# A change to a kernel

A Trainium2 kernel in raw Bass. Each change is traced through the code before it is run; then its result is given, and at the end why.

## The inputs

From the reference program:

~~~python
kernel_name = 'mk_vit_tower_d1_tok_img768_r4_7ef2d5'
~~~

The reference program's inputs, by name, type and shape:

~~~text
x: float32 [64, 224, 224, 3]
L0_tok_W: float32 [768, 192]
L0_tok_b: float32 [192]
L0_attn_W_A: float32 [192, 12]
L0_attn_W_V: float32 [192, 192]
L0_attn_W_proj: float32 [192, 192]
L0_attn_b_proj: float32 [192]
L0_ffn_slot_params: float32 [192, 8, 4]
L0_ffn_scale: float32 []
L0_ffn_W_down: float32 [8, 192, 24]
L0_ffn_b_down: float32 [8, 24]
L0_ffn_W_up: float32 [8, 24, 192]
L0_ffn_b_up: float32 [8, 192]
~~~

## The kernel

This version passes the check below. Parts that the changes do not touch are left out, as marked.

~~~python
import numpy as np
from contextlib import ExitStack
import concourse.bass as bass
from concourse import mybir
from concourse.alu_op_type import AluOpType as ALU
F32 = mybir.dt.float32
F32R = mybir.dt.float32r
ACT = mybir.ActivationFunctionType
AX = mybir.AxisListType
IMAGES, SIDE, PATCH, COLORS = 64, 224, 16, 3
GRID = SIDE // PATCH
TOK = GRID * GRID
HALF = TOK // 2
QTR = HALF // 2
DIM = 192
CH = DIM // 2
PIX = PATCH * COLORS
PDIM = PATCH * PIX
KQ = PDIM // 128
HEADS = 12
HD = DIM // HEADS
GI = 8
GROUPS = IMAGES // GI
GROWS = GI * GRID
QI = 4
NE, NP = 8, 4
SLOTS = NE * NP
HID = DIM // 8
J_ACT = 4
J_VEC = GRID - J_ACT
LN_EPS, L2_EPS = 1e-5, 1e-6
def tables():
    j = np.arange(HALF)[:, None]
    k_even, k_odd = 2 * np.arange(QTR), 2 * np.arange(QTR) + 1
    def cos_sin(tokens, cos_k, sin_k):
        w = 2 * np.pi / TOK
        return np.cos(w * tokens * cos_k), np.sin(w * tokens * sin_k)
    k = np.concatenate([k_even, k_odd])
    even_c, even_s = cos_sin(j, k_even[None], k_even[None])
    even_s[:, 0] = (-1.0) ** j[:, 0]
    odd_c, odd_s = cos_sin(j, k_odd[None], k_odd[None])
    forward = np.stack([np.concatenate([even_c, even_s], 1), np.concatenate([odd_c, odd_s], 1)], 1)
    t = np.arange(TOK)
    inv_c, inv_s = cos_sin(t[None], k[:, None], k[:, None])
    weight = np.where(k == 0, 1.0, 2.0)[:, None] / TOK
    inv_c, inv_s = inv_c * weight, inv_s * weight
    inv_s[0] = (-1.0) ** t / TOK
    inverse = np.stack([inv_c, inv_s], 1)
    all_c, all_s = cos_sin(t[:, None], k[None], k[None])
    own_s = all_c.copy()
    own_s[:, 0] = (-1.0) ** t
    heads = np.stack([all_c, own_s, -all_s], 1) / TOK
    heads = heads.reshape(2, HALF, 3, HALF).transpose(1, 0, 2, 3)
    mask = np.zeros((128, 2, NE, NP))
    one = np.zeros((128, 1))
    for n in range(NE):
        mask[32 * (n % 4):32 * (n % 4) + HID + 1, n // 4, n, :] = 1.0
        one[32 * (n % 4) + HID] = 1.0
    out = {"ident": np.eye(128), "forward": forward, "inverse": inverse, "heads": heads,
           "mask": mask.reshape(128, 2, SLOTS), "one": one}
    return {n: np.ascontiguousarray(a, dtype=np.float32) for n, a in out.items()}
def build(nc, x, tok_W, tok_b, W_A, W_V, W_proj, b_proj, slot_params, scale, W_down, b_down, W_up,
          b_up, t_ident, t_forward, t_inverse, t_heads, t_mask, t_one, out):
    ctx = ExitStack()
    with ctx:
        def sb(name, shape, dtype=F32):
            return ctx.enter_context(nc.sbuf_tensor(name, shape, dtype))
        def sb_parts(name, shape):
            return [sb(name + part, shape, F32R) for part in ("_hi", "_lo")]
        def sem(name):
            return ctx.enter_context(nc.semaphore(name))
        ident = sb("ident", [128, 128])
        fwd = sb("fwd", [HALF, 2, HALF])
        inv = sb("inv", [HALF, 2, TOK])
        headb = sb("headb", [HALF, 2, 3, HALF])
        mask = sb("mask", [128, 2, SLOTS])
        one = sb("one", [128, 1])
        w_tok = sb("w_tok", [128, KQ, DIM])
        b_tok = sb("b_tok", [GROWS, DIM])
        w_a = sb("w_a", [CH, 2, 32])
        w_v = sb("w_v", [CH, 2, DIM])
        w_p = sb("w_p", [CH + 1, 2, DIM])
        w_v_parts = sb_parts("w_v", [CH, 2, DIM])
        w_p_parts = sb_parts("w_p", [CH + 1, 2, DIM])
        inv_parts = sb_parts("inv", [HALF, 2, TOK])
        slots = sb("slots", [CH, 2, SLOTS])
        slots_sq = sb("slots_sq", [CH, 2, SLOTS])
        slot_norm = sb("slot_norm", [CH, 4, 2, NP])
        slots_n = sb("slots_n", [CH, 2, SLOTS])
        scale_c = sb("scale_c", [CH, 1])
        halves = sb("halves", [128, 2, 2, QI])
        neg_halves = sb("neg_halves", [128, 2, QI])
        w_dn = sb("w_dn", [CH, 2, NE, 32])
        w_up = sb("w_up", [128, 2, DIM])
        b_dn = sb("b_dn", [128, 2])
        x_raw = [sb(f"x_raw{i}", [GROWS, PATCH, GRID // 2 * PIX]) for i in range(2)]
        x_pat = [sb(f"x_pat{i}", [GROWS, PDIM]) for i in range(2)]
        x_t = [sb(f"x_t{i}", [128, KQ, GROWS]) for i in range(2)]
        h_rows = sb("h_rows", [GROWS, GRID, DIM])
        h = sb("h", [HALF, 2, GI, DIM])
        h1_rows = sb("h1_rows", [GROWS, 2 * GI * DIM])
        h1 = h1_rows[0:HALF, :].rearrange("p (c b d) -> p c b d", c=2, b=GI)
        first_rows = h1_rows[:, 0:GRID * DIM].rearrange("p (j d) -> p j d", d=DIM)
        st = sb("st", [HALF, 2, QI, 6])
        sm = sb("sm", [HALF, 5, 2, QI])
        xln = [sb(f"xln{i}", [HALF, 2, DIM]) for i in range(QI)]
        sumdif = [sb(f"sumdif{i}", [HALF, 2, DIM]) for i in range(QI)]
        spec = [sb(f"spec{i}", [CH, 2, TOK]) for i in range(QI)]
        spec_parts = [sb_parts(f"spec{i}", [CH, 2, TOK]) for i in range(QI)]
        zh = sb("zh", [128, TOK])
        zh_t = sb("zh_t", [HALF, 2, 128])
        z_e = sb("z_e", [128, TOK])
        z_n = sb("z_n", [128, TOK])
        z_m = sb("z_m", [128, 3])
        z_t = sb("z_t", [HALF, 2, 128])
        coef = sb("coef", [HALF, 4, QI, HEADS])
        v_own = [sb(f"v_own{i}", [HALF, 2, DIM]) for i in range(2)]
        v_cross = [sb(f"v_cross{i}", [HALF, 2, DIM]) for i in range(2)]
        u_spec = [sb(f"u_spec{i}", [HALF, 2, DIM]) for i in range(2)]
        u_parts = [sb_parts(f"u_spec{i}", [HALF, 2, DIM]) for i in range(2)]
        mix_parts = [sb_parts(f"mix_t{i}", [CH + 1, 2, TOK]) for i in range(2)]
        st2 = sb("st2", [HALF, 2, QI, 6])
        sm2 = sb("sm2", [HALF, 8, 2, QI])
        xn = sb("xn", [HALF, QI, 2, DIM])
        xn_t = [sb(f"xn_t{i}", [CH, 2, TOK]) for i in range(2)]
        lg = sb("lg", [128, TOK])
        d_e = sb("d_e", [128, TOK])
        d_m = sb("d_m", [128, 3])
        d_t = sb("d_t", [HALF, 2, 128])
        c_s = sb("c_s", [HALF, 2 * QI, SLOTS])
        c_e = sb("c_e", [HALF, 2 * QI, SLOTS])
        c_n = sb("c_n", [HALF, 2 * QI, SLOTS])
        c_m = sb("c_m", [HALF, 3, 2 * QI])
        c_t = sb("c_t", [128, 2, HALF])
        xs = sb("xs", [128, DIM])
        xs_t = sb("xs_t", [CH, 2, QI, NE, NP])
        hid = sb("hid", [128, 2, QI * NP])
        hid1 = sb("hid1", [128, 2, QI * NP])
        hid_blk = sb("hid_blk", [128, 2, QI, NE, NP])
        y_blk = sb("y_blk", [128, 2, DIM])
        o_sb = [sb(f"o_sb{i}", [HALF, 2, QI, DIM]) for i in range(2)]
        bank = [ctx.enter_context(nc.psum_tensor(f"bank{i}", [128, 512], F32)) for i in range(8)]
        TR, HB, P, F = bank[0], bank[1], bank[2:6], bank[6:8]
        s_embed = sem("s_embed")
        s_const = sem("s_const")
        s_zero = sem("s_zero")
        s_pool = sem("s_pool")
        s_ready = sem("s_ready")
        s_x = [sem(f"s_x{i}") for i in range(2)]
        s_x_first = sem("s_x_first")
        s_pat_a = sem("s_pat_a")
        s_pat_v = sem("s_pat_v")
        s_tr = sem("s_tr")
        s_xt = sem("s_xt")
        s_tok = sem("s_tok")
        s_rows = sem("s_rows")
        s_h = [sem(f"s_hq{i}") for i in range(2)]
        s_var = sem("s_var")
        s_rstd = sem("s_rstd")
        s_xln = sem("s_xln")
        s_sd = sem("s_sd")
        s_A = sem("s_A")
        s_spec = sem("s_spec")
        s_spec_lo = sem("s_spec_lo")
        s_parts = sem("s_parts")
        s_u_hi = sem("s_u_hi")
        s_u_lo = sem("s_u_lo")
        s_mix_lo = sem("s_mix_lo")
        s_zp = sem("s_zp")
        s_za = sem("s_za")
        s_zv = sem("s_zv")
        s_B = sem("s_B")
        s_v = sem("s_v")
        s_u = sem("s_u")
        s_E = sem("s_E")
        s_mix = sem("s_mix")
        s_D = sem("s_D")
        s_h1 = sem("s_h1")
        s_var2 = sem("s_var2")
        s_root = sem("s_root")
        s_xn = sem("s_xn")
        s_X = sem("s_X")
        s_xnt = sem("s_xnt")
        s_L = sem("s_L")
        s_lmax = sem("s_lmax")
        s_la = sem("s_la")
        s_LT = sem("s_LT")
        s_DT = sem("s_DT")
        s_dt = sem("s_dt")
        s_csub = sem("s_csub")
        s_cexp = sem("s_cexp")
        s_cn = sem("s_cn")
        s_CT = sem("s_CT")
        s_ct = sem("s_ct")
        s_XS = sem("s_XS")
        s_xs = sem("s_xs")
        s_XST = sem("s_XST")
        s_xst = sem("s_xst")
        s_DN = sem("s_DN")
        s_gelu = sem("s_gelu")
        s_blk = sem("s_blk")
        s_UP = sem("s_UP")
        s_yb = sem("s_yb")
        s_Y = sem("s_Y")
        s_o = sem("s_o")
        s_out = [sem(f"s_out{i}") for i in range(2)]
        s_vn = sem("s_vn")
        s_vh = sem("s_vh")
        s_vf = sem("s_vf")
        x_v = x.rearrange("b (i r) (s w) c -> s (b i) r (w c)", r=PATCH, s=2)
        out_v = out.rearrange("(q b) (c p) d -> q p c b d", b=QI, p=HALF)
        first = [
            (ident[:, :], t_ident), (w_tok[:, :, :], tok_W.rearrange("(q p) e -> p q e", p=128)),
            (b_tok[:, :], tok_b.rearrange("(o e) -> o e", o=1).to_broadcast([GROWS, DIM])),
        ]
        consts = [
            (fwd[:, :, :], t_forward), (inv[:, :, :], t_inverse),
            (headb[:, :, :, :], t_heads), (mask[:, :, :], t_mask), (one[:, :], t_one),
            (w_v[:, :, :], W_V.rearrange("(s p) e -> p s e", p=CH)),
            (w_p[0:CH, :, :], W_proj.rearrange("(s p) e -> p s e", p=CH)),
            (w_p[CH:CH + 1, 1, :], b_proj.rearrange("(o e) -> o e", o=1)),
            (slots[:, :, :], slot_params.rearrange("(s p) n m -> p s (n m)", p=CH)),
            (scale_c[:, :], scale.to_broadcast([CH, 1])),
        ]
        padded = [(w_a[:, :, 0:HEADS], W_A.rearrange("(s p) e -> p s e", p=CH))]
        for s in range(2):
            padded.append((w_dn[:, s, :, 0:HID], W_down[:, s * CH:(s + 1) * CH, :].rearrange("n p m -> p n m")))
        for n in range(NE):
            at = 32 * (n % 4)
            padded.append((w_up[at:at + HID, n // 4, :], W_up[n]))
            padded.append((w_up[at + HID:at + HID + 1, n // 4, :], b_up[n:n + 1, :]))
            padded.append((b_dn[at:at + HID, n // 4:n // 4 + 1], b_down[n:n + 1, :].rearrange("o m -> m o")))
        N_CONST = 16 * (len(consts) + len(padded))
        block = ctx.enter_context(nc.Block())
        @block.sync
        def _(sp):
            def held(*values):
                return [v if isinstance(v, int) else sp.snap(v) for v in values]
# ... lines 239 to 242 left out
                def load_x(s):
                    sp.wait_ge(s_pat_v, (x_out0, x_out1)[s])
                    sp.dma_start(x_raw[s][:, :, :], x_v[s, bass.ds(x_row, GROWS)]).then_inc(s_x[s], 16)
                def store(quad, outputs, q):
                    sp.wait_ge(s_o, outputs)
                    for c in range(2):
                        sp.dma_start(out_v[bass.ds(quad, 1), :, c].rearrange("o p b d -> (o p) b d"),
                                     o_sb[q][:, c, :, :]).then_inc(s_out[q], 16)
# ... lines 251 to 263 left out
            def move_h(q, src=h_rows):
                for b in range(q * QI, q * QI + QI):
                    for c in range(2):
                        r0 = b * GRID + c * (GRID // 2)
                        sp.dma_start(h[:, c, b, :], src[r0:r0 + GRID // 2, :, :]).then_inc(s_h[q], 16)
# ... lines 269 to 307 left out
            nc.gpsimd.memset(mix_parts[1][0][CH:CH + 1, :, :].bitcast(F32), 1.0).then_inc(s_zero, 1)
            def halves_sums(g, q):
                quad = 2 * g + q
                pool.wait_ge(s_var, quad + 1)
                nc.gpsimd.tensor_tensor(sm[:, 1, :, :], sm[:, 3, :, :], neg_halves[0:HALF, :, :],
                                        ALU.pow).then_inc(s_rstd, 1)
                for i in range(QI):
                    pool.wait_ge(s_xln, quad * QI + i + 1)
                    if not isinstance(quad, int) or quad > 0:
                        pool.wait_ge(s_A, quad * QI + i - 3)
                    a = xln[i]
                    nc.gpsimd.tensor_tensor(sumdif[i][:, 0, :], a[:, 0, :], a[:, 1, :], ALU.add)
                    nc.gpsimd.tensor_tensor(sumdif[i][:, 1, :], a[:, 0, :], a[:, 1, :],
                                            ALU.subtract).then_inc(s_sd, 1)
            def roots(quad):
                pool.wait_ge(s_var2, quad + 1)
                nc.gpsimd.tensor_tensor(sm2[:, 5:7, :, :], sm2[:, 2:4, :, :], halves[0:HALF, :, :, :],
                                        ALU.pow).then_inc(s_root, 1)
            def spectra_low(quad):
                for i in range(QI):
                    b = quad * QI + i
                    pool.wait_ge(s_spec, b + 1)
                    if not isinstance(quad, int) or quad > 0:
                        pool.wait_ge(s_B, b - 3)
                    hi, lo = spec_parts[i]
                    nc.gpsimd.tensor_tensor(lo[:, :, :], spec[i][:, :, :], hi[:, :, :].bitcast(F32),
                                            ALU.subtract).then_inc(s_spec_lo, 1)
            def spectra_sums(quad):
                for i in range(QI):
                    b = quad * QI + i
                    pool.wait_ge(s_v, b + 1)
                    if i >= 2 or not isinstance(quad, int) or quad > 0:
                        pool.wait_ge(s_u_lo, b - 1)
                    nc.gpsimd.tensor_tensor(u_spec[i % 2][:, :, :], v_own[i % 2][:, :, :], v_cross[i % 2][:, :, :],
                                            ALU.add).then_inc(s_u, 1)
            def group(g, before, after):
                if before:
                    roots(2 * g - 1)
                spectra_low(2 * g)
                halves_sums(g, 1)
                spectra_sums(2 * g)
                roots(2 * g)
                spectra_low(2 * g + 1)
                spectra_sums(2 * g + 1)
                if after:
                    halves_sums(g + 1, 0)
            halves_sums(0, 0)
            pool.wait_ge(s_zero, 1)
            pool.wait_ge(s_ready, 2)
            nc.gpsimd.tensor_tensor(slot_norm[:, 1], slot_norm[:, 0], halves[0:CH, 0, :, :], ALU.pow).then_inc(s_ready, 1)
            group(0, False, True)
            with pool.Fori(1, GROUPS - 1) as g:
                group(g, True, True)
            group(GROUPS - 1, True, False)
            roots(2 * GROUPS - 1)
        @block.scalar
        def _(act):
            def x_evac(g, j, halves=(0, 1), start=False):
                n = g * GRID + j
                for i in halves:
                    if i == 0 and (j >= 2 or not isinstance(g, int) or g > 0):
                        act.wait_ge(s_tok, n - 1)
                    act.wait_ge(s_tr, 2 * n + i + 1)
                    src = (TR, F[0])[i] if start else TR
                    nc.scalar.copy(x_t[j % 2][:, 3 * i:3 * i + 3, :],
                                   src[:, 0:3 * GROWS].rearrange("p (q m) -> p q m", q=3)).then_inc(s_xt, 1)
            def patches(g, j):
                if isinstance(g, int) and g == 0:
                    act.wait_ge((s_x_first, s_x[0])[j // 2], 16)
                elif j == 0:
                    act.wait_ge(s_x[0], 16 * g + 16)
                nc.scalar.copy(x_pat[j % 2][:, :].rearrange("p (r c) -> p r c", r=PATCH),
                               x_raw[0][:, :, j * PIX:(j + 1) * PIX]).then_inc(s_pat_a, 1)
            def two_halves(bk, parts, n):
                return bk[0:parts, 0:2 * n].rearrange("p (c k) -> p c k", c=2)
            def spectra(quad, i):
                act.wait_ge(s_A, quad * QI + i + 1)
                src = P[i % 2][0:CH, 0:2 * TOK].rearrange("p (s k) -> p s k", s=2)
                nc.scalar.copy(spec[i][:, :, :], src)
                nc.scalar.copy(spec_parts[i][0][:, :, :], src).then_inc(s_spec, 1)
            def head_step(quad, step):
                act.wait_ge(s_zp, quad * 5 + step + 1)
                if step == 0:
                    nc.scalar.copy(zh[:, :], P[0][:, 0:TOK]).then_inc(s_za, 1)
                elif step == 1:
                    nc.scalar.copy(zh_t[:, :, :], two_halves(P[1], HALF, 128)).then_inc(s_za, 1)
                elif step == 2:
                    act.wait_ge(s_zv, quad * 2 + 1)
                    nc.scalar.activation(z_e[:, :], P[0][:, 0:TOK], ACT.Exp, bias=z_m[:, 0:1],
                                         accum_out=z_m[:, 1:2]).then_inc(s_za, 1)
                elif step == 3:
                    nc.scalar.copy(z_t[:, :, :], two_halves(P[1], HALF, 128)).then_inc(s_za, 1)
                else:
                    c = P[0][0:HALF, 0:3 * QI * HEADS].rearrange("p (k b h) -> p k b h", k=3, b=QI)
                    nc.scalar.copy(coef[:, 0:3, :, :], c)
                    nc.scalar.mul(coef[:, 3, :, :], c[:, 2], -1.0).then_inc(s_za, 1)
            def u_high(quad, i):
                b = quad * QI + i
                act.wait_ge(s_u, b + 1)
                if i >= 2 or not isinstance(quad, int) or quad > 0:
                    act.wait_ge(s_E, b - 1)
                nc.scalar.copy(u_parts[i % 2][0][:, :, :], u_spec[i % 2][:, :, :]).then_inc(s_u_hi, 1)
            def mixed(quad, i):
                b = quad * QI + i
                act.wait_ge(s_E, b + 1)
                if i >= 2 or not isinstance(quad, int) or quad > 0:
                    act.wait_ge(s_D, b - 1)
                nc.scalar.copy(mix_parts[i % 2][0][0:CH, :, :], two_halves(P[2], CH, TOK)).then_inc(s_mix, 1)
            def xn_evac(quad, i):
                act.wait_ge(s_X, quad * QI + i + 1)
                nc.scalar.copy(xn_t[i % 2][:, :, :], two_halves(F[i % 2], CH, TOK)).then_inc(s_xnt, 1)
            def logits_copy(quad):
                act.wait_ge(s_L, quad + 1)
                nc.scalar.copy(lg[:, :], P[3][:, 0:TOK]).then_inc(s_la, 1)
            def dispatch_exp(quad):
                act.wait_ge(s_lmax, quad + 1)
                nc.scalar.activation(d_e[:, :], P[3][:, 0:TOK], ACT.Exp, bias=d_m[:, 0:1],
                                     accum_out=d_m[:, 1:2]).then_inc(s_la, 1)
            def dispatch_evac(quad):
                act.wait_ge(s_DT, quad + 1)
                nc.scalar.copy(d_t[:, :, :], two_halves(F[1], HALF, 128)).then_inc(s_dt, 1)
            def combine_exp(quad):
                act.wait_ge(s_csub, quad + 1)
                nc.scalar.activation(c_e[:, :, :], c_s[:, :, :], ACT.Exp).then_inc(s_cexp, 1)
            def combine_evac(quad):
                act.wait_ge(s_CT, quad + 1)
                nc.scalar.copy(c_t[:, :, :], two_halves(F[0], 128, HALF)).then_inc(s_ct, 1)
            def slots_evac(quad):
                act.wait_ge(s_XST, quad + 1)
                nc.scalar.copy(xs_t[:, :, :, :, :].rearrange("p s b n m -> p s (b n m)"),
                               two_halves(P[3], CH, 128)).then_inc(s_xst, 1)
            def gelu(quad):
                act.wait_ge(s_DN, quad + 1)
                for i in range(2):
                    last = nc.scalar.activation(hid[:, i, :], F[1][:, i * QI * NP:(i + 1) * QI * NP], ACT.Gelu,
                                                bias=b_dn[:, i:i + 1])
                last.then_inc(s_gelu, 1)
            def y_evac(quad):
                act.wait_ge(s_UP, quad + 1)
                for b in range(QI):
                    at = slice(32 * b, 32 * b + 32)
                    last = nc.scalar.copy(y_blk[at, b % 2, :], F[1][at, 0:DIM])
                last.then_inc(s_yb, 1)
            def step(g, q, tok, att=True, ffn=True, early=0):
                quad, behind = 2 * g + q, 2 * g + q - 1
                def done(slot):
                    return slot < early
                def embed(slot, halves=(0, 1), early=False):
                    j = (0, 9)[q] + slot
                    if done(slot) and not early:
                        return
                    if tok and j < GRID:
                        x_evac(g + 1, j, halves)
                        if j + 2 < J_ACT and 1 in halves:
                            patches(g + 1, j + 2)
                def at(f, *a):
                    if att:
                        f(quad, *a)
                def ex(f, *a):
                    if ffn:
                        f(behind, *a)
                if q == 0 and tok:
                    patches(g + 1, 0)
                    patches(g + 1, 1)
                for slot in range(early):
                    embed(slot, early=True)
                at(spectra, 0)
                at(spectra, 1)
                embed(0, (0,))
                at(spectra, 2)
                embed(0, (1,))
                at(spectra, 3)
                embed(1)
                at(head_step, 0)
                ex(xn_evac, 0)
                ex(xn_evac, 1)
                embed(2, (0,))
                ex(xn_evac, 2)
                embed(2, (1,))
                ex(xn_evac, 3)
                at(head_step, 1)
                ex(logits_copy)
                embed(3)
                ex(dispatch_exp)
                at(head_step, 2)
                embed(4)
                ex(combine_exp)
                ex(dispatch_evac)
                at(head_step, 3)
                embed(5)
                at(head_step, 4)
                ex(combine_evac)
                ex(slots_evac)
                ex(gelu)
                embed(6, (0,))
                at(u_high, 0)
                embed(6, (1,))
                at(u_high, 1)
                at(mixed, 0)
                ex(y_evac)
                at(u_high, 2)
                at(mixed, 1)
                if q == 0:
                    embed(7)
                at(mixed, 2)
                at(u_high, 3)
                if q == 0:
                    embed(8)
                at(mixed, 3)
            for j in range(2):
                patches(0, j)
            for j in range(GRID):
                x_evac(0, j, start=True)
                if j + 2 < J_ACT:
                    patches(0, j + 2)
            act.wait_ge(s_const, N_CONST)
            step(0, 0, True, ffn=False, early=5)
            step(0, 1, True)
            with act.Fori(1, GROUPS - 1) as g:
                step(g, 0, True)
                step(g, 1, True)
# ... lines 529 to 532 left out
        def _(dve):
            LINKS = {"norm": (s_vn, 3), "heads": (s_vh, 1), "experts": (s_vf, 11)}
            linked = {}
            def link(ins, quad, part):
                own, each = LINKS[part]
                linked[part] = linked.get(part, 0) % each + 1
                ins.then_inc(own, 1)
                dve.wait_ge(own, quad * each + linked[part])
            def patches(g, j):
                n = g * GRID + j
                s, w = j // 7, j % 7
                if j in (J_ACT, 7):
                    dve.wait_ge(s_x[s], 16 * g + 16)
                dve.wait_ge(s_tr, 2 * n - 2)
                nc.vector.tensor_copy(x_pat[j % 2][:, :].rearrange("p (r c) -> p r c", r=PATCH),
                                      x_raw[s][:, :, w * PIX:(w + 1) * PIX]).then_inc(s_pat_v, 1)
            def rows(g, j, start=False):
                dve.wait_ge(s_tok, g * GRID + j + 1)
                if j == 0 and (not isinstance(g, int) or g > 1):
                    dve.wait_ge(s_h[0], 128 * g)
                    dve.wait_ge(s_h[1], 128 * g)
                src = (HB, F[1])[j % 2] if start else HB
                dst = first_rows if start else h_rows
                nc.vector.tensor_tensor(dst[:, j, :], src[0:GROWS, 0:DIM], b_tok[:, :],
                                        ALU.add).then_inc(s_rows, 1)
            def moments(stats, m, quad, part):
                me, mo = stats[:, :, :, 1], stats[:, :, :, 4]
                nc.vector.tensor_tensor(m[:, 0, :, :], me, mo, ALU.add)
                nc.vector.tensor_tensor(m[:, 4, :, :], me, mo, ALU.subtract)
                link(nc.vector.tensor_tensor(m[:, 2, :, :], stats[:, :, :, 2], stats[:, :, :, 5], ALU.add), quad, part)
                nc.vector.tensor_scalar(m[:, 0, :, :], m[:, 0, :, :], 0.5, None, ALU.mult)
                nc.vector.tensor_scalar(m[:, 2, :, :], m[:, 2, :, :], 1.0 / DIM, None, ALU.mult)
                link(nc.vector.scalar_tensor_tensor(m[:, 4, :, :], m[:, 4, :, :], 0.25,
                                                    m[:, 4, :, :], ALU.mult, ALU.mult), quad, part)
# ... lines 567 to 579 left out
            def norm(g, q, i):
                quad = 2 * g + q
                if i == 0:
                    dve.wait_ge(s_rstd, quad + 1)
                if not isinstance(quad, int) or quad > 0:
                    dve.wait_ge(s_sd, quad * QI + i - 3)
                for c in range(2):
                    last = nc.vector.tensor_scalar(xln[i][:, c, :], h[:, c, q * QI + i, :], sm[:, 0, c, i:i + 1],
                                                   sm[:, 1, c, i:i + 1], ALU.subtract, ALU.mult)
                last.then_inc(s_xln, 1)
            def head_max(quad):
                dve.wait_ge(s_zp, quad * 5 + 3)
                nc.vector.tensor_reduce(z_m[:, 0:1], P[0][:, 0:TOK], AX.X, ALU.max, negate=True).then_inc(s_zv, 1)
            def head_norm(quad):
                dve.wait_ge(s_za, quad * 5 + 3)
                link(nc.vector.reciprocal(z_m[:, 2:3], z_m[:, 1:2]), quad, "heads")
                nc.vector.tensor_scalar(z_n[:, :], z_e[:, :], z_m[:, 2:3], None, ALU.mult).then_inc(s_zv, 1)
            def products(quad, i):
                b = quad * QI + i
                dve.wait_ge(s_B, b + 1)
                if i >= 2 or not isinstance(quad, int) or quad > 0:
                    dve.wait_ge(s_u, b - 1)
                v = P[i % 2][0:HALF, 0:2 * DIM].rearrange("p (s h d) -> p s h d", s=2, d=HD)
                for dst, c0 in ((v_own, 0), (v_cross, 2)):
                    at = dst[i % 2][:, :, :] if c0 == 0 else dst[i % 2][:, ::-1, :]
                    last = nc.vector.tensor_tensor(at.rearrange("p s (h d) -> p s h d", d=HD),
                                                   v, coef_view(coef, c0, i), ALU.mult)
                last.then_inc(s_v, 1)
            def u_low(quad, i):
                dve.wait_ge(s_u_hi, quad * QI + i + 1)
                hi, lo = u_parts[i % 2]
                nc.vector.tensor_tensor(lo[:, :, :], u_spec[i % 2][:, :, :], hi[:, :, :].bitcast(F32),
                                        ALU.subtract).then_inc(s_u_lo, 1)
            def mixed_low(quad, i):
                dve.wait_ge(s_mix, quad * QI + i + 1)
                hi, lo = mix_parts[i % 2]
                nc.vector.tensor_tensor(lo[0:CH, :, :], P[2][0:CH, 0:2 * TOK].rearrange("p (c k) -> p c k", c=2),
                                        hi[0:CH, :, :].bitcast(F32), ALU.subtract).then_inc(s_mix_lo, 1)
# ... lines 618 to 634 left out
            def unit_scale(quad):
                dve.wait_ge(s_root, quad + 1)
                link(nc.vector.scalar_tensor_tensor(sm2[:, 7, :, :], sm2[:, 6, :, :], L2_EPS,
                                                    sm2[:, 5, :, :], ALU.mult, ALU.add), quad, "experts")
                link(nc.vector.reciprocal(sm2[:, 1, :, :], sm2[:, 7, :, :]), quad, "experts")
            def unit(quad, i, q):
                for c in range(2):
                    last = nc.vector.tensor_scalar(xn[:, i, c, :], h1[:, c, q * QI + i, :], sm2[:, 0, c, i:i + 1],
                                                   sm2[:, 1, c, i:i + 1], ALU.subtract, ALU.mult)
                last.then_inc(s_xn, 1)
            def slot_max(quad):
                dve.wait_ge(s_L, quad + 1)
                dve.wait_ge(s_la, quad * 2 + 1)
                nc.vector.tensor_reduce(d_m[:, 0:1], P[3][:, 0:TOK], AX.X, ALU.max, negate=True).then_inc(s_lmax, 1)
            def slot_recip(quad):
                dve.wait_ge(s_la, quad * 2 + 2)
                link(nc.vector.reciprocal(d_m[:, 2:3], d_m[:, 1:2]), quad, "experts")
            def combine_sub(quad):
                dve.wait_ge(s_LT, quad + 1)
                l_t = F[0][0:HALF, 0:256].rearrange("p (k s) -> p k s", s=SLOTS)
                link(nc.vector.tensor_reduce(c_m[:, 0, :], l_t, AX.X, ALU.max), quad, "experts")
                nc.vector.tensor_tensor(c_s[:, :, :], l_t, spread(c_m[:, 0, :]), ALU.subtract).then_inc(s_csub, 1)
            def combine_norm(quad):
                dve.wait_ge(s_cexp, quad + 1)
                link(nc.vector.tensor_reduce(c_m[:, 1, :], c_e[:, :, :], AX.X, ALU.add), quad, "experts")
                link(nc.vector.reciprocal(c_m[:, 2, :], c_m[:, 1, :]), quad, "experts")
                nc.vector.tensor_tensor(c_n[:, :, :], c_e[:, :, :], spread(c_m[:, 2, :]), ALU.mult).then_inc(s_cn, 1)
            def slot_inputs(quad):
                dve.wait_ge(s_XS, quad + 1)
                nc.vector.tensor_scalar(xs[:, :], P[2][:, 0:DIM], d_m[:, 2:3], None, ALU.mult).then_inc(s_xs, 1)
            def hidden_blocks(quad):
                dve.wait_ge(s_gelu, quad + 1)
                link(nc.vector.tensor_scalar(hid1[:, :, :], hid[:, :, :], one[:, 0:1], None, ALU.add), quad, "experts")
                for i in range(2):
                    last = nc.vector.tensor_tensor(hid_blk[:, i], over_experts(hid1[:, i, :]),
                                                   over_images(mask[:, i, :]), ALU.mult)
                last.then_inc(s_blk, 1)
            def output(quad, u, q):
                c, pair = u // 2, u % 2
                if u == 0 and (not isinstance(quad, int) or quad >= 2):
                    dve.wait_ge(s_out[q], 16 * (quad + 1 - q))
                dve.wait_ge(s_Y, quad * 4 + u + 1)
                b0 = q * QI + 2 * pair
                nc.vector.tensor_tensor(o_sb[q][:, c, 2 * pair:2 * pair + 2, :],
                                        F[u % 2][0:HALF, 0:2 * DIM].rearrange("p (b d) -> p b d", b=2),
                                        h1[:, c, b0:b0 + 2, :], ALU.add).then_inc(s_o, 1)
            def split_weights():
                dve.wait_ge(s_const, N_CONST)
                dve.wait_ge(s_zero, 1)
                whole = ((w_v, w_v_parts), (w_p, w_p_parts), (inv, inv_parts))
                for w, (hi, _) in whole:
                    nc.vector.tensor_copy(hi[...], w[...]).then_inc(s_parts, 1)
                dve.wait_ge(s_parts, 3)
                for w, (hi, lo) in whole:
                    nc.vector.tensor_tensor(lo[...], w[...], hi[...].bitcast(F32), ALU.subtract).then_inc(s_parts, 1)
            def scale_slots():
# ... lines 691 to 703 left out
                for s in range(2):
                    last = nc.vector.tensor_tensor(slots_n[:, s, :].rearrange("p (n m) -> p n m", m=NP),
                                                   slots[:, s, :].rearrange("p (n m) -> p n m", m=NP),
                                                   slot_norm[:, 0, s, :].unsqueeze(1).to_broadcast([CH, NE, NP]), ALU.mult)
# ... lines 708 to 710 left out
                def done(slot):
                    return slot < early
                def embed(slot, early=False):
                    j = (0, 9)[q] + slot
                    if done(slot) and not early:
                        return
                    if tok and J_ACT <= j + 2 < GRID:
                        patches(g + 1, j + 2)
                    if tok and 1 <= j <= GRID:
                        rows(g + 1, j - 1)
                def at(f, *a):
                    if att:
                        f(quad, *a)
                def ex(f, *a):
                    if ffn:
                        f(behind, *a)
                def ahead(f, *a):
                    if q == 0 and att:
                        f(g, 1, *a)
                    elif tok:
                        f(g + 1, 0, *a)
# ... lines 732 to 817 left out
        def _(pe):
            def mm(dst, lhsT, rhs, start=True, stop=True, **kw):
                return nc.tensor.matmul(dst, lhsT, rhs, start=start, stop=stop, **kw)
            def mm_parts(dst, lhs, rhs, start=True, stop=True):
                mm(dst, lhs[0], rhs[0], start=start, stop=False)
                mm(dst, lhs[0], rhs[1], start=False, stop=False)
                return mm(dst, lhs[1], rhs[0], start=False, stop=stop)
            def turn_x(g, j, i, start=False):
                n = g * GRID + j
# ... lines 827 to 829 left out
                    pe.wait_ge(s_pat_v, g * J_VEC + j - J_ACT + 1)
                if start and j >= 1:
                    pe.wait_ge(s_xt, 2 * n - 1 + i)
                elif not start:
                    pe.wait_ge(s_xt, 2 * n + i)
                dst = (TR, F[0])[i] if start else TR
                for q in range(3):
                    k = 3 * i + q
                    last = nc.tensor.transpose(dst[:, q * GROWS:(q + 1) * GROWS],
                                               x_pat[j % 2][:, k * 128:(k + 1) * 128], ident[0:GROWS, 0:GROWS])
                last.then_inc(s_tr, 1)
            def embed_x(g, j, i, start=False):
                n = g * GRID + j
                if i == 0 and (j >= 2 or not start):
                    pe.wait_ge(s_rows, n - 1 if start else n)
                pe.wait_ge(s_xt, 2 * n + 1 + i)
                dst = (HB, F[1])[j % 2] if start else HB
                for k in range(3 * i, 3 * i + 3):
                    last = mm(dst[0:GROWS, 0:DIM], x_t[j % 2][:, k, :], w_tok[:, k, :],
                              start=(k == 0), stop=(k == KQ - 1))
                if i == 1:
                    last.then_inc(s_tok, 1)
            def forward(quad, i):
                pe.wait_ge(s_sd, quad * QI + i + 1)
                if i >= 2:
                    pe.wait_ge(s_spec, quad * QI + i - 1)
                dst = P[i % 2][0:CH, 0:2 * TOK].rearrange("p (s c k) -> p s c k", s=2, c=2)
                for s in range(2):
                    for e in range(2):
                        last = mm(dst[:, s, :, e * QTR:(e + 1) * QTR], sumdif[i][:, e, s * CH:(s + 1) * CH],
                                  fwd[:, e, :])
                last.then_inc(s_A, 1)
            def head_step(quad, k):
                if k == 0:
                    pe.wait_ge(s_spec, quad * QI + QI)
                    for i in range(QI):
                        for s in range(2):
                            last = mm(P[0][32 * i:32 * i + 32, 0:TOK], w_a[:, s, :], spec[i][:, s, :],
                                      start=(s == 0), stop=(s == 1))
                elif k == 1:
                    pe.wait_ge(s_za, quad * 5 + 1)
                    for c in range(2):
                        last = nc.tensor.transpose(P[1][0:HALF, c * 128:(c + 1) * 128],
                                                   zh[:, c * HALF:(c + 1) * HALF], ident[:, :])
                elif k == 2:
                    pe.wait_ge(s_za, quad * 5 + 2)
                    for c in range(2):
                        last = mm(P[0][:, 0:TOK], zh_t[:, c, :], inv[:, c, :], start=(c == 0), stop=(c == 1))
                elif k == 3:
                    pe.wait_ge(s_zv, quad * 2 + 2)
                    for c in range(2):
                        last = nc.tensor.transpose(P[1][0:HALF, c * 128:(c + 1) * 128],
                                                   z_n[:, c * HALF:(c + 1) * HALF], ident[:, :])
                else:
                    pe.wait_ge(s_za, quad * 5 + 4)
                    for k in range(3):
                        dst = P[0][0:HALF, k * QI * HEADS:(k + 1) * QI * HEADS].rearrange("p (b h) -> p b h", b=QI)
                        for c in range(2):
                            rows_c = z_t[:, c, :].rearrange("p (b h) -> p b h", b=QI)[:, :, 0:HEADS]
                            last = mm(dst, headb[:, c, k, :], rows_c, start=(c == 0), stop=(c == 1))
                last.then_inc(s_zp, 1)
            def values(quad, i):
                if i == 0:
                    pe.wait_ge(s_za, quad * 5 + 5)
                    pe.wait_ge(s_parts, 6)
                elif i >= 2:
                    pe.wait_ge(s_v, quad * QI + i - 1)
                pe.wait_ge(s_spec_lo, quad * QI + i + 1)
                for c in range(2):
                    for s in range(2):
                        last = mm_parts(P[i % 2][0:HALF, c * DIM:(c + 1) * DIM],
                                        [part[:, s, c * HALF:(c + 1) * HALF] for part in spec_parts[i]],
                                        [part[:, s, :] for part in w_v_parts], start=(s == 0), stop=(s == 1))
                last.then_inc(s_B, 1)
            def inverse(quad, i):
                b = quad * QI + i
                pe.wait_ge(s_u_lo, b + 1)
                if i >= 1 or not isinstance(quad, int) or quad > 0:
                    pe.wait_ge(s_mix_lo, b)
                for s in range(2):
                    for c in range(2):
                        last = mm_parts(P[2][0:CH, s * TOK:(s + 1) * TOK],
                                        [part[:, c, s * CH:(s + 1) * CH] for part in u_parts[i % 2]],
                                        [part[:, c, :] for part in inv_parts], start=(c == 0), stop=(c == 1))
                last.then_inc(s_E, 1)
            def project(quad, i):
                b = quad * QI + i
                pe.wait_ge(s_mix_lo, b + 1)
                if i >= 1 or not isinstance(quad, int) or quad > 0:
                    pe.wait_ge(s_h1, b)
                for c in range(2):
                    tk = slice(c * HALF, (c + 1) * HALF)
                    dst, (hi, lo), (w_hi, w_lo) = P[3][0:HALF, c * DIM:(c + 1) * DIM], mix_parts[i % 2], w_p_parts
                    mm_parts(dst, (hi[0:CH, 0, tk], lo[0:CH, 0, tk]), (w_hi[0:CH, 0, :], w_lo[0:CH, 0, :]), stop=False)
                    mm(dst, hi[:, 1, tk], w_hi[:, 1, :], start=False, stop=False)
                    mm(dst, hi[:, 1, tk], w_lo[:, 1, :], start=False, stop=False)
                    last = mm(dst, lo[0:CH, 1, tk], w_hi[0:CH, 1, :], start=False)
                last.then_inc(s_D, 1)
            def turn_units(quad, i):
                pe.wait_ge(s_xn, quad * QI + i + 1)
                if i >= 2:
                    pe.wait_ge(s_xnt, quad * QI + i - 1)
                elif not isinstance(quad, int) or quad > 0:
                    pe.wait_ge(s_o, quad * 4)
                for s in range(2):
                    for c in range(2):
                        at = s * TOK + c * HALF
                        last = nc.tensor.transpose(F[i % 2][0:CH, at:at + HALF], xn[:, i, c, s * CH:(s + 1) * CH],
                                                   ident[0:HALF, 0:HALF])
                last.then_inc(s_X, 1)
            def logits(quad, i):
                pe.wait_ge(s_xnt, quad * QI + i + 1)
                for s in range(2):
                    last = mm(P[3][32 * i:32 * i + 32, 0:TOK], slots_n[:, s, :], xn_t[i % 2][:, s, :],
                              start=(s == 0), stop=(s == 1))
                if i == QI - 1:
                    last.then_inc(s_L, 1)
            def turn_logits(quad):
                pe.wait_ge(s_la, quad * 2 + 1)
                for c in range(2):
                    last = nc.tensor.transpose(F[0][0:HALF, c * 128:(c + 1) * 128],
                                               lg[:, c * HALF:(c + 1) * HALF], ident[:, :])
                last.then_inc(s_LT, 1)
            def turn_dispatch(quad):
                pe.wait_ge(s_la, quad * 2 + 2)
                for c in range(2):
                    last = nc.tensor.transpose(F[1][0:HALF, c * 128:(c + 1) * 128],
                                               d_e[:, c * HALF:(c + 1) * HALF], ident[:, :])
                last.then_inc(s_DT, 1)
            def slot_inputs(quad):
                pe.wait_ge(s_dt, quad + 1)
                for i in range(QI):
                    for c in range(2):
                        last = mm(P[2][32 * i:32 * i + 32, 0:DIM], d_t[:, c, 32 * i:32 * i + 32],
                                  xn[:, i, c, :], start=(c == 0), stop=(c == 1))
                last.then_inc(s_XS, 1)
            def turn_slots(quad):
                pe.wait_ge(s_xs, quad + 1)
                for s in range(2):
                    last = nc.tensor.transpose(P[3][0:CH, s * 128:(s + 1) * 128],
                                               xs[:, s * CH:(s + 1) * CH], ident[:, :])
                last.then_inc(s_XST, 1)
            def turn_combine(quad):
                pe.wait_ge(s_cn, quad + 1)
                for c in range(2):
                    last = nc.tensor.transpose(F[0][:, c * HALF:(c + 1) * HALF],
                                               c_n[:, c * QI:(c + 1) * QI, :].rearrange("p b s -> p (b s)"),
                                               ident[0:HALF, 0:HALF])
                last.then_inc(s_CT, 1)
            def expert_down(quad):
                pe.wait_ge(s_xst, quad + 1)
                for n in range(NE):
                    i = n // 4
                    for s in range(2):
                        last = mm(F[1][32 * (n % 4):32 * (n % 4) + 32, QI * NP * i:QI * NP * (i + 1)].rearrange(
                            "p (b m) -> p b m", m=NP), w_dn[:, s, n, :], xs_t[:, s, :, n, :],
                            start=(s == 0), stop=(s == 1))
                last.then_inc(s_DN, 1)
            def expert_up(quad):
                pe.wait_ge(s_blk, quad + 1)
                for i in range(2):
                    last = mm(F[1][:, 0:DIM], hid_blk[:, i].rearrange("p b n m -> p (b n m)"),
                              w_up[:, i, :], start=(i == 0), stop=(i == 1))
                last.then_inc(s_UP, 1)
            def combine(quad, c):
                if c == 0:
                    pe.wait_ge(s_ct, quad + 1)
                    pe.wait_ge(s_yb, quad + 1)
                else:
                    pe.wait_ge(s_o, quad * 4 + 2)
                for pair in range(2):
                    at = slice(64 * pair, 64 * pair + 64)
                    mm(F[pair][0:HALF, 0:2 * DIM], c_t[at, c, :],
                       y_blk[at, :, :].rearrange("p b d -> p (b d)")).then_inc(s_Y, 1)
            def step(g, q, tok, att=True, ffn=True, early=0):
                quad, behind = 2 * g + q, 2 * g + q - 1
                def done(slot):
                    return slot < early
                def embed(slot, halves=(0, 1), early=False):
                    j = (0, 9)[q] + slot
                    for i in halves if early or not done(slot) else ():
                        if tok and j < GRID:
                            turn_x(g + 1, j, i)
                        if tok and 1 <= j <= GRID:
                            embed_x(g + 1, j - 1, i)
                def at(f, *a):
                    if att:
                        f(quad, *a)
                def ex(f, *a):
                    if ffn:
                        f(behind, *a)
                for slot in range(early):
                    embed(slot, early=True)
                if early:
                    pe.wait_ge(s_const, N_CONST)
                    pe.wait_ge(s_zero, 1)
                at(forward, 0)
                at(forward, 1)
                embed(0, (0,))
                at(forward, 2)
                embed(0, (1,))
                at(forward, 3)
                embed(1)
                at(head_step, 0)
                ex(turn_units, 0)
                ex(turn_units, 1)
                embed(2, (0,))
                ex(logits, 0)
                ex(turn_units, 2)
                ex(logits, 1)
                embed(2, (1,))
                ex(turn_units, 3)
                ex(logits, 2)
                at(head_step, 1)
                ex(logits, 3)
                embed(3)
                at(head_step, 2)
                ex(turn_logits)
                embed(4)
                ex(turn_dispatch)
                at(head_step, 3)
                embed(5, (0,))
                ex(slot_inputs)
                embed(5, (1,))
                at(head_step, 4)
                ex(turn_combine)
                at(values, 0)
                ex(turn_slots)
                at(values, 1)
                ex(expert_down)
                at(values, 2)
                embed(6)
                at(inverse, 0)
                ex(expert_up)
                at(values, 3)
                at(inverse, 1)
                at(project, 0)
                ex(combine, 0)
                if q == 0:
                    embed(7)
                at(inverse, 2)
                at(project, 1)
                if q == 0:
                    embed(8)
                at(inverse, 3)
                at(project, 2)
                ex(combine, 1)
                at(project, 3)
            pe.wait_ge(s_embed, 48)
            for i in range(2):
                turn_x(0, 0, i, start=True)
            for j in range(GRID):
                for i in range(2):
                    if j + 1 < GRID:
                        turn_x(0, j + 1, i, start=True)
                for i in range(2):
                    embed_x(0, j, i, start=True)
            step(0, 0, True, ffn=False, early=5)
            pe.wait_ge(s_ready, 7)
            pe.wait_ge(s_rows, GRID)
            step(0, 1, True)
            with pe.Fori(1, GROUPS - 1) as g:
                step(g, 0, True)
                step(g, 1, True)
            step(GROUPS - 1, 0, False)
            step(GROUPS - 1, 1, False)
            step(GROUPS, 0, False, att=False)
def coef_view(c, first, image):
    v = c[:, first:first + 2, image, :]
    return v.unsqueeze(3).to_broadcast([HALF, 2, HEADS, HD])
def spread(v):
    return v.unsqueeze(2).to_broadcast([HALF, 2 * QI, SLOTS])
def over_experts(v):
    return v.rearrange("p (b o m) -> p b o m", o=1, m=NP).to_broadcast([128, QI, NE, NP])
def over_images(v):
    return v.rearrange("p (o n m) -> p o n m", o=1, m=NP).to_broadcast([128, QI, NE, NP])
_INS = ["x", "L0_tok_W", "L0_tok_b", "L0_attn_W_A", "L0_attn_W_V", "L0_attn_W_proj", "L0_attn_b_proj",
        "L0_ffn_slot_params", "L0_ffn_scale", "L0_ffn_W_down", "L0_ffn_b_down", "L0_ffn_W_up", "L0_ffn_b_up"]
def kernel(**inputs):
    import concourse.bacc as bacc
    from concourse.bass_utils import run_bass_kernel_spmd
    nc = bacc.Bacc("TRN2", target_bir_lowering=False, num_devices=1)
    arrays, args = {}, []
    for name in _INS:
        a = np.ascontiguousarray(inputs[name])
        if a.ndim == 0 or name == "L0_ffn_scale":
            a = a.reshape(1, 1)
        arrays[f"in_{name}"] = a
    for name, a in tables().items():
        arrays[f"table_{name}"] = a
    for name, a in arrays.items():
        args.append(nc.dram_tensor(name, a.shape, mybir.dt.from_np(a.dtype), kind="ExternalInput").ap())
    args.append(nc.dram_tensor("out", (IMAGES, TOK, DIM), F32, kind="ExternalOutput").ap())
    build(nc, *args)
    r = run_bass_kernel_spmd(nc, [arrays], core_ids=[0])
    return r.results[0]["out"]
~~~

## The check

Each version is built for the chip and then run in the instruction-level simulator with its race detector on. The run must end, and the outputs must be finite and agree with the reference within bounds. A version can fail by a data race, a semaphore race, a deadlock, NaN or inf, wrong values, a read of memory that it has not written, or a refusal by the build. The simulator fills memory that was never written with NaN and refuses most reads of bytes that still belong to an earlier tile.

## Change 1, to the kernel above

~~~diff
--- before.py
+++ after.py
@@ -122,7 +122,7 @@
         st2 = sb("st2", [HALF, 2, QI, 6])
         sm2 = sb("sm2", [HALF, 8, 2, QI])
         xn = sb("xn", [HALF, QI, 2, DIM])
-        xn_t = [sb(f"xn_t{i}", [CH, 2, TOK]) for i in range(2)]
+        xn_t = [sb(f"xn_t{i}", [CH, 2, TOK]) for i in range(QI)]
         lg = sb("lg", [128, TOK])
         d_e = sb("d_e", [128, TOK])
         d_m = sb("d_m", [128, 3])
@@ -415,7 +415,7 @@
                 nc.scalar.copy(mix_parts[i % 2][0][0:CH, :, :], two_halves(P[2], CH, TOK)).then_inc(s_mix, 1)
             def xn_evac(quad, i):
                 act.wait_ge(s_X, quad * QI + i + 1)
-                nc.scalar.copy(xn_t[i % 2][:, :, :], two_halves(F[i % 2], CH, TOK)).then_inc(s_xnt, 1)
+                nc.scalar.copy(xn_t[i][:, :, :], two_halves(F[i % 2], CH, TOK)).then_inc(s_xnt, 1)
             def logits_copy(quad):
                 act.wait_ge(s_L, quad + 1)
                 nc.scalar.copy(lg[:, :], P[3][:, 0:TOK]).then_inc(s_la, 1)
@@ -937,13 +937,13 @@
                         last = nc.tensor.transpose(F[i % 2][0:CH, at:at + HALF], xn[:, i, c, s * CH:(s + 1) * CH],
                                                    ident[0:HALF, 0:HALF])
                 last.then_inc(s_X, 1)
-            def logits(quad, i):
-                pe.wait_ge(s_xnt, quad * QI + i + 1)
-                for s in range(2):
-                    last = mm(P[3][32 * i:32 * i + 32, 0:TOK], slots_n[:, s, :], xn_t[i % 2][:, s, :],
-                              start=(s == 0), stop=(s == 1))
-                if i == QI - 1:
-                    last.then_inc(s_L, 1)
+            def logits(quad):
+                pe.wait_ge(s_xnt, quad * QI + QI)
+                for i in range(QI):
+                    for s in range(2):
+                        last = mm(P[3][32 * i:32 * i + 32, 0:TOK], slots_n[:, s, :], xn_t[i][:, s, :],
+                                  start=(s == 0), stop=(s == 1))
+                last.then_inc(s_L, 1)
             def turn_logits(quad):
                 pe.wait_ge(s_la, quad * 2 + 1)
                 for c in range(2):
@@ -1034,14 +1034,11 @@
                 ex(turn_units, 0)
                 ex(turn_units, 1)
                 embed(2, (0,))
-                ex(logits, 0)
                 ex(turn_units, 2)
-                ex(logits, 1)
+                at(head_step, 1)
+                ex(turn_units, 3)
                 embed(2, (1,))
-                ex(turn_units, 3)
-                ex(logits, 2)
-                at(head_step, 1)
-                ex(logits, 3)
+                ex(logits)
                 embed(3)
                 at(head_step, 2)
                 ex(turn_logits)
~~~

### Trace

1. The hunks in order.
- Hunk a: `xn_t` goes from 2 to QI=4 SBUF buffers of [96, 2, 196] fp32.
- Hunk b: the ACT `xn_evac` writes `xn_t[i]` instead of `xn_t[i % 2]`. PSUM sources F[0]/F[1] and `s_xnt` are unchanged.
- Hunk c: the PE `logits` loses its image argument, waits once on `s_xnt` for `quad * QI + QI`, and issues 8 matmuls into P[3]. One `s_L` increment follows.
- Hunk d: the PE order becomes turn_units 0, 1, embed(2,(0,)), turn_units 2, head_step 1, turn_units 3, embed(2,(1,)), logits, embed 3, head_step 2.

2. Space. One `xn_t` buffer is 2·196·4 = 1568 bytes per partition, so growth is 3136. Sum in bytes by group:
- ident through b_tok: 512+784+1568+2352+256+4+4608+768 = 10852.
- w_a, w_v, w_p and the three split pairs: 256+1536+1536+3072+3072+3136 = 12608, total 23460.
- slots through b_dn: 256+256+128+256+4+64+32+2048+1536+8 = 4588, total 28048.
- x_raw 43008, x_pat 6144, x_t 5376, h_rows 10752, h 12288, h1_rows 12288: 89856, total 117904.
- st, sm, xln, sumdif, spec, spec_parts: 192+160+6144+6144+6272+12544 = 31456, total 149360.
- zh through coef: 784+1024+784+784+12+1024+768 = 5180, total 154540.
- v_own, v_cross, u_spec, u_parts, mix_parts: 3072·3+6144+6272 = 21632, total 176172.
- st2, sm2, xn, xn_t: 192+256+6144+6272 = 12864, total 189036.
- lg through c_t: 784+784+12+1024+3072+96+784 = 6556, total 195592.
- xs, xs_t, hid, hid1, hid_blk, y_blk, o_sb: 768+1024+128+128+1024+1536+12288 = 16896, total 212488.

The Trainium skill's SBUF page gives 224 KiB less 16 KiB of scratch, about 208 KiB or about 212,800 bytes. That leaves about 300 bytes. Should each tensor round up to 32 bytes, the five tiny tensors add 120, the seven 784-byte ones 112, and headb 16: 248 in all, or 212736. It still fits, by less than 100 bytes. The margin is thin, and any builder reserve is not visible, so a small build risk remains.

3. Who writes `xn_t[i]` before `logits` reads it? For behind=0, xn_evac 0..3 raise `s_xnt` to 1, 2, 3, 4; `logits` waits for 4. For behind=7 it waits for 32, and for behind=15, 64. Only ACT increments `s_xnt`, in order. All four buffers, each [0:96, 2, 196], are fully written by a copy from `two_halves(F[i % 2], CH, TOK)`. The single wait covers every read.

4. Can the next quad's `xn_evac` overwrite `xn_t[i]` while `logits` reads it? `act.wait_ge(s_X, quad * QI + i + 1)` needs the next quad's turn_units, issued on PE after the old logits. The TensorE page states that matmuls start and complete in program order, so that increment follows the old reads. ACT has also already passed `act.wait_ge(s_L, quad + 1)` in `logits_copy`. That overwrite is ordered.

5. F banks without the interleaved logits waits. The removed waits were `s_xnt` at +1, +2, +3. turn_units 2 overwrites F[0] and itself waits for `quad * QI + i - 1` = +1, after xn_evac 0; turn_units 3 waits for +2, after xn_evac 1 read F[1]. Later, turn_logits writes F[0] after `s_la` 2q+1, and `logits_copy` follows xn_evac 2 and 3 on ACT. turn_dispatch writes F[1] after `s_la` 2q+2. No bank is reused ahead of its reader.

6. P[3] and its flags. Each image writes partitions 32i..32i+31, a separate quadrant, with start on s=0 and no other group there between the two s. Bits are per bank × quadrant by the PSUM page, so the four groups do not clear one another. The previous P[3] user is `project` of that quad, read by the omitted `residual`; units are made from its `h1`, and turn_units waits on `s_xn`. Readers `logits_copy` and `slot_max` wait for `s_L`, raised once per quad by the final matmul; slot_max additionally waits for `s_la`, keeping the two readers apart.

7. head_step 1 moved earlier. It waits for `s_za` at quad*5+1, from ACT head_step 0, which precedes xn_evac 0 on ACT. It writes P[1]; the last reader, spectra 3, is covered by head_step 0's `s_spec` wait. ACT reads P[1] in its own head_step 1 after `s_zp`+2. Then PE head_step 2 needs `s_za`+2, after xn_evac 3; turn_units 3 is already issued by PE. The order of `s_zp` increments is unchanged.

8. Does embed(2,(1,)) after turn_units 3 form a cycle with ACT? ACT order: head_step 0, xn_evac 0, 1, x_evac half 0, xn_evac 2, x_evac half 1, xn_evac 3, head_step 1. x_evac half 0 needs PE embed(2,(0,)), still earlier. xn_evac 2 needs turn_units 2, before head_step 1. Half 1 waits for the delayed embed; PE reaches it through head_step 1 (`s_za`+1, already possible) and turn_units 3 (`s_xnt`+2, already possible). Then xn_evac 3 follows and releases logits. There is no PE–ACT cycle.

9. And with DVE? turn_units 3 waits for `s_xn` +4, from unit 3. For g+1's j=2, DVE `patches` for j=4 waits for `s_tr` 2n−2, that is both halves of j=2, and `rows` for j=1 waits for `s_tok`; both come from embed(2,(1,)). If DVE placed embed(2) before unit 3, PE and DVE would now block each other, since the old order issued that embed first. DVE's order in `step` is left out. `unit` itself has no wait, needing only `unit_scale` after `s_root`; units 0 and 1 are already required before PE's embed 2. No printed line shows the cycle, but this stays open.

10. Embedding accumulation. embed_x halves form one group in HB across the moved instructions, which write P[1], F[0], F[1] and not HB. TR's half 1 waits for `s_xt` 2n+1, still from x_evac half 0. The group survives the wider gap.

11. Ends. step(0,0) has ffn=False, so logits is skipped; step(GROUPS,0) has att=False, leaving units then logits(15) with `s_xnt` 64. In Fori, `quad * QI + QI` has a form already used by head_step's `s_spec` wait. No old `ex(logits, i)` call remains.

12. Weighing: no printed line yields a fault. The riskiest new access is the 8-matmul read of four `xn_t` buffers, closed by `pe.wait_ge(s_xnt, quad * QI + QI)`. Remaining risks are the unseen DVE order (deadlock) and the thin SBUF margin (refusal). The forecast is a pass.

Verdict before the run: it passes the check (chance of passing: 71 in 100).

### Result

The version passed the check. It also gave the right result on a Trainium2 chip.

## Why change 1 passed

A near version deadlocked:

~~~text
DeadlockException: Deadlock detected!
simulate(): machine quiescent with 43 timeline(s) still parked — deadlock:
  core 0 I-124: parked on SemWait { wait: SyncWait { sync_type: semaphore, id: 113, ant_name: Some("s_rows"), wait_mode: sem_ge_imm, wait_value: Some(28), wait_reg: None }, receive_overhead_ns: 0 }
  core 0 I-1741: parked on SemWait { wait: SyncWait { sync_type: semaphore, id: 142, ant_name: Some("s_L"), wait_mode: sem_ge_imm, wait_value: Some(1), wait_reg: None }, receive_overhead_ns: 11 }
[cut]
~~~

From that version to this one:

~~~diff
--- before.py
+++ after.py
@@ -1039,6 +1039,6 @@
                 ex(turn_units, 3)
                 embed(2, (1,))
+                ex(logits)
                 embed(3)
-                ex(logits)
                 at(head_step, 2)
                 ex(turn_logits)
~~~

The place that could most easily break is where `ex(logits)` sits relative to `embed(3)` on PE. ACT runs `ex(logits_copy)` before its own `embed(3)`, and `logits_copy` waits for `s_L`, raised by the last matmul of `logits`. PE's `embed(3)` needs ACT: `turn_x` waits for `s_xt` at 2n+i, so half 1 needs `x_evac` of half 0 of the same patch column. `logits` must therefore precede `embed(3)` on PE, as this version has it.

The near version put `ex(logits)` after `embed(3)`. In `step(0, 1, True)`, quad 0 is behind and slot 3 is j=12, n=26. At the latest, `turn_x(1, 12, 1)` waits for `s_xt` 53, which `x_evac(1, 12)` half 0 would raise after `logits_copy`. The message shows a wait for `s_L` at 1, likely that `logits_copy` or DVE's `slot_max`. The `s_rows` wait for 28 is likely a consumer of group 1's finished rows; its line is left out. The cut message names no PE wait.

The rule comes from the code; the message supports it. In the passing kernel, `ex(logits, 3)` also stood before `embed(3)`. The four `xn_t` buffers are covered by `pe.wait_ge(s_xnt, quad * QI + QI)`.

The trace in hindsight. Step 8 decided most of it: it walked PE against ACT through the delayed `embed(2,(1,))` up to logits. It stopped there and did not show that logits must precede `embed(3)` because ACT's `logits_copy` does; step 12 named the `xn_t` read as riskiest instead. The step 2 sum recounts to 212488 bytes, about 300 under about 212,800.

Step 9 rested on the left-out DVE order and left it open; step 6 leaned on the left-out `residual`. The result settles both doubts that step 12 kept: the build accepts the space, and the unseen DVE order makes no deadlock in this version. The chip run gave the right result too.

To carry over. When matmuls are gathered or moved on an in-order queue, compare the place of their consumer's wait on the other engine: here `logits` must be issued before any PE block whose waits ACT meets only after `logits_copy`.
